# A change to a kernel

A Trainium2 kernel in raw Bass. Each change is traced through the code before it is run; then its result is given, and at the end why.

## The inputs

The reference program's inputs, by name, type and shape:

~~~text
x: float32 [16, 64, 512]
ctx_4096: float32 [16, 64, 512]
fside_Bx32xSxS2_0: float32 [16, 32, 64, 64]
mask_1x1xSxS2_ff0: float32 [1, 1, 64, 64]
mask_BxSxS2_bk0: bool [16, 64, 64]
L0_xattn_q_proj_w: float32 [4096, 512]
L0_xattn_k_proj_w: float32 [1024, 512]
L0_xattn_v_proj_w: float32 [1024, 512]
L0_xattn_o_proj_w: float32 [512, 4096]
L0_xattn_q_norm_w: float32 [128]
L0_xattn_k_norm_w: float32 [128]
L0_ffn_weight: float32 [512, 512]
L0_ffn_bias: float32 [512]
L0_ffn_gate_w: float32 [8, 512]
L0_ffn_in_channel_scale: float32 [8, 512]
L0_ffn_out_channel_scale: float32 [8, 512]
L1_xattn_Wq: float32 [512, 512]
L1_xattn_bq: float32 [512]
L1_xattn_Wk: float32 [512, 512]
L1_xattn_bk: float32 [512]
L1_ffn_W_base: float32 [512, 512]
L1_ffn_b_base: float32 [512]
L1_ffn_enc0: float32 [32, 512]
L1_ffn_enc1: float32 [8, 512]
L1_ffn_coefs0: float32 [3, 512, 32]
L1_ffn_coefs1: float32 [3, 512, 8]
L1_ffn_mask0: bool [3, 512, 32]
L1_ffn_mask1: bool [3, 512, 8]
L2_xattn_Wq: float32 [512, 4096]
L2_xattn_Wk: float32 [512, 4096]
L2_xattn_Wv: float32 [512, 4096]
L2_xattn_Wo: float32 [4096, 512]
L2_ffn_W_base: float32 [512, 512]
L2_ffn_b_base: float32 [512]
L2_ffn_W_gate: float32 [8, 512]
L2_ffn_W_thr: float32 [512]
L2_ffn_b_thr: float32 [1]
L2_ffn_A_w: float32 [8, 16, 512]
L2_ffn_B_w: float32 [8, 512, 16]
L3_xattn_Wq: float32 [512, 4096]
L3_xattn_Wk: float32 [512, 512]
L3_xattn_Wv: float32 [512, 512]
L3_xattn_Wo: float32 [4096, 512]
L3_ffn_W_base: float32 [512, 512]
L3_ffn_b_base: float32 [512]
L3_ffn_W_router: float32 [8, 512]
L3_ffn_A: float32 [8, 16, 512]
L3_ffn_B: float32 [8, 512, 16]
~~~

## The kernel

This version passes the check below. Parts that the changes do not touch are left out, as marked.

~~~python
import math
from contextlib import ExitStack
import concourse.bass as bass
from concourse import mybir
FP32 = mybir.dt.float32
FP16 = mybir.dt.float16
BF16 = mybir.dt.bfloat16
U8 = mybir.dt.uint8
U32 = mybir.dt.uint32
ALU = mybir.AluOpType
ACT = mybir.ActivationFunctionType
AX = mybir.AxisListType
RMAX = bass.bass_isa.ReduceOp.max
P = 128
B, S, D = 16, 64, 512
TOK = B * S
TILES = TOK // P
KC = D // P
HG = 4
GROUPS = 8
UNITS = GROUPS * TILES
SCALE = 1.0 / math.sqrt(P)
EPS = 1e-5
LARGE = 1.0e30
FLOOR = 1.0e25
C_W = 2048.0
C_X = 31.0
C_N = 64.0
E8, R16 = 8, 16
R40 = 40
def at(t, per, plus):
    if isinstance(t, int):
        return per * t + plus
    r, d = t
    return r * (2 * per) + (per * d + plus)
class Signal:
    def __init__(self, sem, base=0):
        self.sem, self.base = sem, base
    def by(self, value):
        if isinstance(value, int):
            value = max(value, 0)
        return self.sem, value + self.base
class Chain:
    def __init__(self, signal):
        self.own, self.sem, self.count, self.base, self.per = signal, signal.sem, 0, 0, 0
    def next(self, t=0):
        self.count += 1
        return self.own.by(at(t, self.per, self.base + self.count) if self.per else self.base + self.count)
    def start_periods(self, first, per):
        self.base, self.per, self.count = self.base + self.count - first * per, per, 0
    def next_period(self, check=True):
        assert not check or self.count == self.per, (self.count, self.per)
        self.count = 0
    def end_periods(self, t):
        self.base, self.per = self.base + self.per * t, 0
def mm3(pe, out, lhs, rhs, first=True, last=True):
    pe.matmul(out, lhs[0], rhs[0], start=first, stop=False)
    pe.matmul(out, lhs[0], rhs[1], start=False, stop=False)
    return pe.matmul(out, lhs[1], rhs[0], start=False, stop=last)
def parity(t):
    return (t if isinstance(t, int) else t[1]) % 2
class Attention:
    CHAIN = {"dve": {0: 0, 2: 16, 3: 8}, "pool": {0: 23, 2: 17, 3: 12}}
# ... lines 64 to 70 stand in the diff
        self.per_slot = {6: [2, 2, 1, 1], 12: [3] * 4, 4: [1] * 4}[self.NT]
        self.pre = ["q", "k", "v"] if layer != 3 else ["k", "v", "q"]
        self.kinds = ["o", "q", "k", "v"] if layer != 3 else ["o", "q"]
        self.NP, self.NK = len(self.pre), len(self.kinds)
        names = ["raw0", "raw1", "w_ss", "w_tot", "w_scale", "w_hi", "w_lo", "misc", "misc_read",
                 "proj", "proj_hi", "proj_lo", "scores", "biased", "top", "exped", "rinv", "probs",
                 "turned", "turned_hi", "turned_lo", "mixed", "mixed_hi", "mixed_lo", "outp", "xadd",
                 "stat", "rstd", "xn", "xt", "xt_hi", "xt_lo", "dve", "pool"]
        names += {0: ["k_tot", "k_rs", "k_n", "k_nhi", "k_nlo", "q_tot", "q_rs"],
                  2: ["bias0", "bias1", "bias_sum", "masks"],
                  3: ["kv", "kv_hi", "kv_lo", "ctx_in", "ctx_hi", "ctx_lo", "kv_scale"]}[layer]
        self.misc_per = self.NK + (6 if layer == 0 else 0)
        slabs = self.NP + 7 * self.NK + 1
        totals = dict.fromkeys(("w_ss", "w_tot", "w_scale", "w_hi", "w_lo"), slabs)
        totals |= {"raw0": 16 * ((slabs + 1) // 2), "raw1": 16 * (slabs // 2), "stat": 1, "rstd": 1}
        totals |= dict.fromkeys(("misc", "misc_read"), self.NP + 7 * self.misc_per + 1 + (6 if layer == 0 else 0))
        totals |= dict.fromkeys(("proj", "proj_hi", "proj_lo"), 16 * self.NT)
        totals |= dict.fromkeys(("xn", "xt", "xt_hi", "xt_lo"), TILES)
        totals |= dict.fromkeys(("scores", "top", "exped", "rinv", "probs", "turned", "turned_hi", "turned_lo",
                                 "mixed", "mixed_hi", "mixed_lo", "outp", "xadd"), UNITS)
        totals |= {"biased": 0 if layer == 3 else UNITS}
        self.s = k.signals(f"a{layer}", names, totals)
    def events(self, t):
        ok = lambda b: t is None or 0 <= 8 * t + b < UNITS
        kinds = {7: 1, 8: 0}.get(t, self.NK)
        out, tile, misc = [], 0, 0
        for slot in range(8):
# ... lines 98 to 142 stand in the diff
                out.append(("tile", todo.pop(0), slot // 4))
        return out
    def periods(self, eng, emit, chain=None, per=0):
        emit(0, self.events(0))
        if chain:
            chain.start_periods(1, per)
        with eng.Fori(0, 3) as r:
            for d in (1, 2):
                emit((r, d), self.events(None))
                if chain:
                    chain.next_period()
        emit(7, self.events(7))
        if chain:
            chain.next_period(False)
        emit(8, self.events(8))
        if chain:
            chain.end_periods(8)
    def group(self, t, b):
        return (parity(t) + b // 8) % 2
    def slab(self, kind, par, part):
        k = self.k
        if kind == "o":
            return k.wo[:, par, part]
        if kind == "q" or self.layer == 2:
            return k.wproj[:, "qkv".index(kind), par, part]
        if self.layer == 0:
            return k.wsmall[:, "qkv".index(kind) - 1, par, part]
        return k.wproj[:, 0, 1, part] if kind == "k" else k.wo[:, 1, part]
    def raw(self, j, kind):
        if self.layer == 0 and kind in "kv":
            return self.k.raw[:, j % 2, 0:512].rearrange("p (c n) -> p c n", c=KC)
        return self.k.raw[:, j % 2, :].rearrange("p (c n) -> p c n", c=KC)
    def xt(self, part, c, lo, n):
        return self.k.xt[:, part, c, lo:lo + n]
    def sp(self, sp):
        k, s = self.k, self.s
        raws = (s["raw0"], s["raw1"])
        def load(kind, g, j, free):
            sp.wait_ge(*s["w_lo"].by(free))
            src = self.dram[kind]
            if kind in "kv" and self.layer == 3:
                src = src[0]
            elif isinstance(g, int):
                src = src[g]
            else:
                src = src[bass.ds(g, 1)].rearrange("o p n -> (o p) n")
            dst = k.raw[:, j % 2, 0:src.shape[-1]]
            sp.dma_start(dst, src).then_inc(raws[j % 2].sem, 16)
        if self.layer == 2:
            sp.dma_start(k.mask_u8[:, :, :], self.dram["mask"]).then_inc(s["masks"].sem, 16)
        for j, kind in enumerate(self.pre):
            load(kind, 0, j, j - 1)
        if self.layer == 3:
            sp.wait_ge(*self.before.by(self.before_count))
            sp.dma_start(k.ctx_in[:, :, :], self.dram["ctx_t"]).then_inc(s["ctx_in"].sem, 16)
        def bias(t, b):
            if isinstance(t, int):
                n = 8 * t + b
                src = self.dram["bias"][n]
                free = n - 1
# ... lines 203 to 208 left out
        def emit(t, events):
            kinds = {7: 1, 8: 0}.get(t, self.NK) if isinstance(t, int) else self.NK
            for slot in range(8):
                if self.layer == 2 and (not isinstance(t, int) or 0 <= 8 * t + slot - 4 < UNITS):
                    bias(t, slot - 4)
                if slot % 2 == 0 and slot // 2 < kinds:
                    n, kind = slot // 2, self.kinds[slot // 2]
# ... lines 216 to 219 left out
    def act(self, act):
# ... lines 221 to 224 left out
        def squares(kind, j, par, raw_count, free=None):
# ... lines 226 to 261 left out
        def emit(t, events):
            for e in events:
                if e[0] == "w_squares":
                    n, kind = e[1], self.kinds[e[1]]
# ... lines 266 to 270 left out
                    else:
                        par, free = 1 - parity(t), (s["proj"], at(t, 2 * self.NT, 0))
# ... lines 273 to 277 left out
                elif e[0] == "w_convert":
                    n, kind = e[1], self.kinds[e[1]]
                    par = parity(t) if kind == "o" else 1 - parity(t)
                    convert(kind, self.NP + n + self.NK * parity(t), par, at(t, self.NK, self.NP + n + 1))
                elif e[0] == "tile":
                    _, m, part = e
                    name = self.tiles[m - self.NT * part]
                    count = at(t, 2 * self.NT, m + 1)
# ... lines 286 to 290 left out
                    if self.layer == 0 and name == "K0":
# ... lines 292 to 296 left out
                        ins.then_inc(s["proj_hi"].sem, 1)
                        continue
                    if self.layer == 0 and name[0] == "Q":
                        if name == "Q0":
# ... lines 301 to 305 left out
                    act.activation(self.dest(name, part, 0), self.shaped(src), ACT.Copy).then_inc(s["proj_hi"].sem, 1)
                elif e[0] == "k_turn":
                    _, misc, part = e
                    act.wait_ge(*s["misc"].by(at(t, self.misc_per, self.NP + misc + 1)))
                    act.activation(k.dest("K0", part, 0), bank[7][:, :], ACT.Copy,
                                   scale=k.wqk[:, 0:1]).then_inc(s["k_nhi"].sem, 1)
                elif e[0] == "q_sum":
                    _, misc, part = e
                    act.wait_ge(*s["misc"].by(at(t, self.misc_per, self.NP + misc + 1)))
                    act.activation(k.qrow[:, :], bank[7][:, :], ACT.Copy).then_inc(s["misc_read"].sem, 1)
                elif e[0] == "scores":
                    b = e[1]
                    act.wait_ge(*s["top"].by(at(t, 8, b + 1)))
                    act.wait_ge(*s["turned"].by(at(t, 8, b - 1)))
                    for h in range(HG):
# ... lines 321 to 349 left out
    def mix_src(self):
        if self.layer == 3:
            return self.k.bank[5][:, :].rearrange("p (b h n) -> p b h n", b=2, h=HG)
        return self.k.bank[5][:, :]
    def mix_dst(self, b, part):
        a = self.k.A[:, b % 2, part, :]
        if self.layer == 3:
            return a.rearrange("p (h b n) -> p b h n", b=2, h=HG)
        return a
    def pe(self, pe):
        k, s, bank = self.k, self.s, self.k.bank
        pe.wait_ge(*self.before.by(self.before_count))
        def w_sum(j, ss_count, free):
            pe.wait_ge(*s["misc_read"].by(free))
            pe.wait_ge(*s["w_ss"].by(ss_count))
            pe.matmul(bank[7][:, 0:1], k.ones[:, :], k.w_ss[:, j % 2:j % 2 + 1],
                      start=True, stop=True).then_inc(s["misc"].sem, 1)
        for j in range(self.NP):
            w_sum(j, j + 1, j)
# ... lines 369 to 377 left out
            pe.wait_ge(*s["ctx_lo"].by(4))
            for m in range(32):
                pe.wait_ge(*s["kv_lo"].by(m - 1))
                for c in range(KC):
                    if m < 16:
                        kvh, q4 = m // 4, m % 4
                        lhs = [self.slab("k", 0, i)[:, c, kvh * P:(kvh + 1) * P] for i in range(2)]
                        rhs = [k.hid[:, i, c, q4 * 4:q4 * 4 + 4, :] for i in range(2)]
                    else:
                        b = m - 16
                        lhs = [k.hid[:, i, c, b, :] for i in range(2)]
                        rhs = [self.slab("v", 0, i)[:, c, :] for i in range(2)]
                    ins = mm3(pe, bank[m % 2][:, :], lhs, rhs, c == 0, c == KC - 1)
                ins.then_inc(s["kv"].sem, 1)
            pe.wait_ge(*s["kv_lo"].by(32))
        def emit(t, events):
            par = parity(t)
            for e in events:
                if e[0] == "w_sum":
                    _, n, misc = e
                    w_sum(self.NP + n + self.NK * par, at(t, self.NK, self.NP + n + 1),
                          at(t, self.misc_per, self.NP + misc))
                elif e[0] == "tile":
                    _, m, part = e
                    name = self.tiles[m - self.NT * part]
                    if m == 0:
                        pe.wait_ge(*s["w_lo"].by(at(t, self.NK, self.NP - (self.layer != 3))))
                    if name == "V0":
                        pe.wait_ge(*s["w_lo"].by(at(t, self.NK, self.NP)))
                    pe.wait_ge(*s["proj_lo"].by(at(t, 2 * self.NT, m - 1)))
                    h = int(name[1])
                    if name[0] in "KV" and self.layer == 0:
                        for tt in range(4):
                            for c in range(KC):
                                lhs = [k.ct[:, i, c, (part * 4 + tt) * P:(part * 4 + tt + 1) * P] for i in range(2)]
                                rhs = [self.slab(name[0].lower(), par, i)[:, c, :] for i in range(2)]
                                ins = mm3(pe, bank[m % 2][:, tt * P:(tt + 1) * P], lhs, rhs, c == 0, c == KC - 1)
                        ins.then_inc(s["proj"].sem, 1)
                        continue
                    for c in range(KC):
                        if name[0] == "V":
                            lhs = [k.ct[:, i, c, (part * 4 + h) * P:(part * 4 + h + 1) * P] for i in range(2)]
                            rhs = [self.slab("v", par, i)[:, c, :] for i in range(2)]
                        else:
                            kind = name[0].lower()
                            lhs = [self.slab(kind, par, i)[:, c, h * P:(h + 1) * P] for i in range(2)]
                            if self.layer == 3:
                                rhs = [k.hid[:, i, c, part * 8:part * 8 + 8, S:2 * S] for i in range(2)]
                            else:
                                src = k.xt if kind == "q" else k.ct
                                rhs = [src[:, i, c, part * 512:(part + 1) * 512] for i in range(2)]
                        ins = mm3(pe, bank[m % 2][:, :], lhs, rhs, c == 0, c == KC - 1)
                    ins.then_inc(s["proj"].sem, 1)
                elif e[0] == "k_turn":
                    _, misc, part = e
                    pe.wait_ge(*s["misc_read"].by(at(t, self.misc_per, self.NP + misc)))
                    pe.wait_ge(*s["k_n"].by(at(t, 2, part + 1)))
                    for tt in range(4):
                        ins = pe.transpose(bank[7][:, tt * P:(tt + 1) * P], k.kraw[:, tt * P:(tt + 1) * P], k.ident[:, :])
                    ins.then_inc(s["misc"].sem, 1)
# ... lines 438 to 444 stand in the diff
                                            start=h + i == 0, stop=h + i == HG)
                    ins.then_inc(s["misc"].sem, 1)
                elif e[0] == "q_turn":
                    _, misc, part = e
                    pe.wait_ge(*s["misc_read"].by(at(t, self.misc_per, self.NP + misc)))
                    for tt in range(4):
                        ins = pe.transpose(bank[7][:, tt * P:(tt + 1) * P], k.qrow[:, tt * P:(tt + 1) * P],
                                           k.ident[:, :])
                    ins.then_inc(s["misc"].sem, 1)
                elif e[0] == "scores":
                    b = e[1]
                    hf, pt = (b // 4) % 2, b % 4
                    pe.wait_ge(*(s["exped"] if self.layer == 3 else s["biased"]).by(at(t, 8, b - 1)))
                    out = bank[2 + b % 2]
                    if b % 4 == 0:
                        need = {0: 5, 2: 8, 3: 4}[self.layer]
                        pe.wait_ge(*s["proj_lo"].by(at(t, 2 * self.NT, self.NT * (b // 4) + need)))
                        if self.layer == 0:
                            pe.wait_ge(*s["k_nlo"].by(at(t, 2, b // 4 + 1)))
                    for j in range(4):
                        if self.layer == 3:
                            b2, hp = j // 2, j % 2
                            lhs = [k.q3[:, i, hf, hp, pt * 2 + b2].rearrange("p h n -> p (h n)") for i in range(2)]
                            rhs = [self.keys3(t, b, i, b2) for i in range(2)]
                        else:
                            kh = 0 if self.layer == 0 else j
                            lhs = [k.Q[:, i, hf, j, pt * P:(pt + 1) * P] for i in range(2)]
                            rhs = [k.K[:, i, hf, kh, pt * P:(pt + 1) * P] for i in range(2)]
                        ins = mm3(pe, out[:, j * P:(j + 1) * P], lhs, rhs)
                    ins.then_inc(s["scores"].sem, 1)
                elif e[0] == "turn":
                    b = e[1]
                    pe.wait_ge(*s["turned_lo"].by(at(t, 8, b)))
                    pe.wait_ge(*s["probs"].by(at(t, 8, b + 1)))
                    for j in range(4):
                        ins = pe.transpose(bank[4][:, j * P:(j + 1) * P], k.E[:, b % 2, j * P:(j + 1) * P], k.ident[:, :])
                    ins.then_inc(s["turned"].sem, 1)
                elif e[0] == "mix":
                    b = e[1]
                    hf, pt = (b // 4) % 2, b % 4
                    pe.wait_ge(*s["mixed_lo"].by(at(t, 8, b)))
                    pe.wait_ge(*s["turned_lo"].by(at(t, 8, b + 1)))
                    if b % 4 == 0 and self.layer != 3:
                        pe.wait_ge(*s["proj_lo"].by(at(t, 2 * self.NT, self.NT * (b // 4) + self.NT)))
                    out = bank[5]
                    pt_ = k.PT[:, b % 2]
                    if self.layer == 0:
                        lhs = [k.V[:, i, hf, 0, pt * P:(pt + 1) * P] for i in range(2)]
                        ins = mm3(pe, out[:, :], lhs, [pt_[:, i, :] for i in range(2)])
                    elif self.layer == 2:
                        for h in range(4):
                            cols = slice(h * P, (h + 1) * P)
                            ins = mm3(pe, out[:, cols], [k.V[:, i, hf, pt, cols] for i in range(2)],
                                      [pt_[:, i, cols] for i in range(2)])
                    else:
                        for b2 in range(2):
                            cols = slice(b2 * 256, (b2 + 1) * 256)
                            ins = mm3(pe, out[:, cols], [self.values3(t, b, i, b2) for i in range(2)],
                                      [pt_[:, i, cols] for i in range(2)])
                    ins.then_inc(s["mixed"].sem, 1)
                elif e[0] == "out":
                    b = e[1]
                    g = self.group(t, b)
                    pe.wait_ge(*s["xadd"].by(at(t, 8, b)))
# ... lines 509 to 530 left out
    def dve(self, dve):
# ... lines 532 to 534 left out
        def total(count):
            dve.wait_ge(*s["misc"].by(count))
        def w_total(j, count):
            dve.wait_ge(*s["misc"].by(count))
# ... lines 539 to 550 left out
            dve.wait_ge(*s["masks"].by(16))
            dve.tensor_scalar(k.mask2[:, :, :], k.mask_u8[:, :, :], -1.0, LARGE, ALU.add, ALU.mult)\
               .then_inc(s["masks"].sem, 1)
        if self.layer == 3:
            dve.wait_ge(*s["kv_scale"].by(1))
            for h in range(4):
                dve.wait_ge(*s["ctx_hi"].by(h + 1))
                dve.scalar_tensor_tensor(out=k.hid_ctx(1, h), in0=k.ctx_in_view(h),
                                         scalar=k.joint[:, 0:1], in1=k.hid_ctx(0, h),
                                         op0=ALU.mult, op1=ALU.subtract).then_inc(s["ctx_lo"].sem, 1)
        dve.wait_ge(*s["rstd"].by(1))
        def norm(t):
            dve.wait_ge(*s["xt"].by(t - 1))
            dve.tensor_scalar(k.Sm[:, t % 2, :], k.x[:, t, :], k.mv[:, t, 0:1], k.rstd[:, t:t + 1],
                              ALU.subtract, ALU.mult).then_inc(s["xn"].sem, 1)
        norm(0)
        for t in range(TILES):
            if t + 1 < TILES:
                norm(t + 1)
            dve.wait_ge(*s["xt_hi"].by(t + 1))
            if self.layer == 3:
                dve.tensor_tensor(k.hid_lat(1, t),
                                  bank[t % 2][:, :].rearrange("p (c b n) -> p c b n", c=KC, b=2),
                                  k.hid_lat(0, t), ALU.subtract).then_inc(s["xt_lo"].sem, 1)
            else:
                dve.tensor_tensor(k.xt[:, 1, :, t * P:(t + 1) * P],
                                  bank[t % 2][:, :].rearrange("p (c n) -> p c n", c=KC),
                                  k.xt[:, 0, :, t * P:(t + 1) * P], ALU.subtract).then_inc(s["xt_lo"].sem, 1)
        if self.layer == 2:
            dve.wait_ge(*s["xt"].by(TILES))
            dve.memset(k.Sm[:, :, :], -LARGE).then_inc(ch.sem, 1)
            dve.wait_ge(*ch.next())
        if self.layer == 3:
            for m in range(32):
                dve.wait_ge(*s["kv_hi"].by(m + 1))
                dve.tensor_tensor(k.kv3(m, 1), bank[m % 2][:, :], k.kv3(m, 0), ALU.subtract).then_inc(s["kv_lo"].sem, 1)
        def emit(t, events):
            par = parity(t)
            for e in events:
                if e[0] == "w_sum":
                    _, n, misc = e
                    w_total(self.NP + n + self.NK * par, at(t, self.misc_per, self.NP + misc + 1))
                elif e[0] == "w_convert":
                    n, kind = e[1], self.kinds[e[1]]
                    low(kind, self.NP + n + self.NK * par, par if kind == "o" else 1 - par,
                        at(t, self.NK, self.NP + n + 1))
                elif e[0] == "tile":
                    _, m, part = e
                    name = self.tiles[m - self.NT * part]
                    dve.wait_ge(*s["proj_hi"].by(at(t, 2 * self.NT, m + 1)))
                    if self.layer == 0 and name == "K0":
                        dve.wait_ge(*s["k_nlo"].by(at(t, 2, part)))
                        dve.tensor_copy(k.kraw[:, :], bank[m % 2][:, :]).then_inc(s["proj_lo"].sem, 1)
                    else:
                        ins = dve.tensor_tensor(self.dest(name, part, 1), self.shaped(bank[m % 2][:, :]),
                                                self.dest(name, part, 0), ALU.subtract)
                        if self.layer == 0 and name[0] == "Q":
                            h = int(name[1])
                            ins = dve.tensor_tensor(k.q_parts[:, 1, h, :], k.qsq[:, h, :], k.q_parts[:, 0, h, :],
                                                    ALU.subtract)
# ... lines 611 to 624 stand in the diff
                    _, misc, part = e
                    dve.wait_ge(*s["k_nhi"].by(at(t, 2, part + 1)))
                    dve.scalar_tensor_tensor(out=k.dest("K0", part, 1), in0=bank[7][:, :], scalar=k.wqk[:, 0:1],
                                             in1=k.dest("K0", part, 0), op0=ALU.mult,
                                             op1=ALU.subtract).then_inc(s["k_nlo"].sem, 1)
                    dve.wait_ge(*s["k_nlo"].by(at(t, 2, part + 1)))
                    dve.tensor_copy(k.peak[:, 5:6], k.peak[:, 4:5]).then_inc(s["misc_read"].sem, 1)
                elif e[0] == "q_turn":
                    _, misc, part = e
                    dve.wait_ge(*s["misc"].by(at(t, self.misc_per, self.NP + misc + 1)))
                    dve.wait_ge(*s["q_rs"].by(at(t, 2, part)))
                    dve.tensor_scalar(k.qtot[:, :].rearrange("p (t h) -> p t h", t=4),
                                      bank[7][:, :].rearrange("p (t n) -> p t n", t=4)[:, :, 0:HG], 1.0 / P, k.eps_q[:, par:par + 1],
                                      ALU.mult, ALU.add).then_inc(s["q_tot"].sem, 1)
                    dve.wait_ge(*s["q_tot"].by(at(t, 2, part + 1)))
                    dve.tensor_copy(k.qtot2[:, :], k.qtot[:, :]).then_inc(s["misc_read"].sem, 1)
                elif e[0] == "scores":
                    b = e[1]
                    i2, g = b % 2, self.group(t, b)
                    pair = b % 8
                    dve.wait_ge(*s["scores"].by(at(t, 8, b + 1)))
                    src = bank[2 + i2]
                    if self.layer == 3:
                        dve.wait_ge(*s["exped"].by(at(t, 8, b - 1)))
                        dve.tensor_reduce(k.nmax[:, i2, :], src[:, :].rearrange("p (h n) -> p h n", h=HG),
                                          AX.X, ALU.max, negate=True).then_inc(ch.sem, 1)
                        dve.wait_ge(*ch.next(t))
                        dve.tensor_scalar(k.nmax2[:, i2, :], k.nmax[:, i2, :], k.qk[:, g:g + 1], None, ALU.mult)\
                           .then_inc(s["top"].sem, 1)
                        continue
                    dve.wait_ge(*s["exped"].by(at(t, 8, b - 1)))
                    if self.layer == 0:
                        if b % 4 == 0:
                            dve.wait_ge(*s["q_rs"].by(at(t, 2, b // 4 + 1)))
                        hf = (b // 4) % 2
                        for h in range(HG):
                            cols = slice(h * P, (h + 1) * P)
                            i = (b % 4) * HG + h
                            ins = dve.scalar_tensor_tensor(out=k.Sm[:, i2, cols], in0=src[:, cols],
                                                           scalar=k.rq[:, hf, i:i + 1], in1=k.mask0[:, :],
                                                           op0=ALU.mult, op1=ALU.add)
                        ins.then_inc(s["biased"].sem, 1)
                    else:
                        dve.wait_ge(*s["bias_sum"].by(at(t, 8, b + 1)))
                        blk = lambda v, q, n: v[q * S:(q + 1) * S, :].rearrange("p (h n) -> p h n", h=HG)[:, :, n]
                        for q in range(2):
                            own = slice(q * S, (q + 1) * S)
                            ins = dve.scalar_tensor_tensor(
                                out=blk(k.Sm[:, i2, :], q, own), in0=blk(src, q, own),
                                scalar=k.qk[own, g:g + 1], in1=blk(k.bias_in[:, i2, :], q, slice(0, S)),
                                op0=ALU.mult, op1=ALU.add)
                        ins.then_inc(s["biased"].sem, 1)
                    dve.wait_ge(*s["biased"].by(at(t, 8, b + 1)))
                    ins = dve.tensor_reduce(k.nmax[:, i2, :], k.Sm[:, i2, :].rearrange("p (h n) -> p h n", h=HG),
                                            AX.X, ALU.max, negate=True)
                    if self.layer == 2:
                        ins.then_inc(ch.sem, 1)
                        dve.wait_ge(*ch.next(t))
                        ins = dve.tensor_scalar(k.nmax[:, i2, :], k.nmax[:, i2, :], FLOOR, None, ALU.min)
                    ins.then_inc(s["top"].sem, 1)
# ... lines 685 to 703 left out
                elif e[0] == "out":
# ... lines 705 to 707 left out
                    dve.scalar_tensor_tensor(out=k.x[:, pair, :], in0=bank[6][:, :], scalar=k.osc[:, g:g + 1],
                                             in1=k.x[:, pair, :], op0=ALU.mult, op1=ALU.add).then_inc(s["xadd"].sem, 1)
        self.periods(dve, emit, ch, self.CHAIN["dve"][self.layer])
    def pool(self, pool):
# ... lines 712 to 714 left out
        def tt(out, a, b, op, t=0, sem=None):
            ins = pool.tensor_tensor(out, a, b, op)
            if sem is None:
                ins.then_inc(ch.sem, 1)
                pool.wait_ge(*ch.next(t))
            else:
                ins.then_inc(sem.sem, 1)
        def scales(kind, j, par, count, t=0):
            pool.wait_ge(*s["misc_read"].by(count))
            i = slice(j % 2, j % 2 + 1)
            tot, sc = k.w_tot[:, i], k.w_scale[:, i]
            kp = slice(par, par + 1)
            inv = k.inv["qkvo".index(kind)][:, kp]
            tt(sc, tot, k.c_mhalf, ALU.pow, t)
            tt(inv, tot, k.c_half, ALU.pow, t)
            tt(inv, inv, k.c_icw, ALU.mult, t)
            last = lambda: tt(sc, sc, k.c_cw, ALU.mult, t, s["w_scale"])
            if self.layer == 0 and kind in "qk":
                tt(k.tmp, sc, k.c_cw, ALU.mult, t)
                if kind == "k":
                    tt(k.tmp, k.tmp, k.s_c[:, 0:1], ALU.mult, t)
                tt(k.tmp, k.tmp, k.tmp, ALU.mult, t)
                tt((k.eps_q if kind == "q" else k.eps_k)[:, kp], k.tmp, k.c_eps, ALU.mult, t)
            if self.layer == 2 and kind == "k":
                tt(k.tmp, inv, k.inv[0][:, kp], ALU.mult, t)
                tt(k.tmp, k.tmp, k.inv_c[:, 0:1], ALU.mult, t)
                tt(k.qk[:, kp], k.tmp, k.c_scale, ALU.mult, t)
            if self.layer == 3 and kind == "q":
                tt(k.tmp, inv, k.inv[1][:, 0:1], ALU.mult, t)
                tt(k.tmp, k.tmp, k.joint[:, 1:2], ALU.mult, t)
                tt(k.tmp, k.tmp, k.joint[:, 1:2], ALU.mult, t)
                tt(k.qk[:, kp], k.tmp, k.c_scale, ALU.mult, t)
            if kind == "o":
                if self.layer == 3:
                    tt(k.tmp, inv, k.inv[2][:, 0:1], ALU.mult, t)
                    tt(k.osc[:, kp], k.tmp, k.joint[:, 1:2], ALU.mult, t)
                else:
                    tt(k.tmp, inv, k.inv[2][:, kp], ALU.mult, t)
                    tt(k.osc[:, kp], k.tmp, k.inv_c[:, 0:1], ALU.mult, t)
            last()
        if self.layer == 3:
            a, b = k.joint[:, 0:1], k.joint[:, 1:2]
            pool.tensor_scalar(a, k.s_c[:, 0:1], 1.0, None, ALU.min).then_inc(ch.sem, 1)
            pool.wait_ge(*ch.next())
            tt(b, a, k.c_mhalf, ALU.pow)
            tt(b, b, b, ALU.mult, 0, s["kv_scale"])
        pool.wait_ge(*s["stat"].by(1))
        if self.layer == 3:
            tt(k.rstd[:, :], k.var[:, :], k.c_mhalf.broadcast_to([P, 8]), ALU.pow)
            tt(k.rstd[:, :], k.rstd[:, :], k.joint[:, 0:1].broadcast_to([P, 8]), ALU.mult, 0, s["rstd"])
        else:
            tt(k.rstd[:, :], k.var[:, :], k.c_mhalf.broadcast_to([P, 8]), ALU.pow, 0, s["rstd"])
        for j, kind in enumerate(self.pre):
            pool.wait_ge(*s["w_lo"].by(j - 1))
            scales(kind, j, 0, j + 1)
        if self.layer == 2:
            pool.wait_ge(*s["masks"].by(17))
        def emit(t, events):
            par = parity(t)
            for e in events:
                if e[0] == "w_sum":
                    _, n, misc = e
                    kind = self.kinds[n]
                    pp = par if kind == "o" else 1 - par
                    pool.wait_ge(*(s["xadd"] if kind == "o" else s["top"]).by(at(t, 8, -7 if kind == "o" else 0)))
                    if kind != "o" and self.layer == 3:
                        pool.wait_ge(*s["exped"].by(at(t, 8, 0)))
                    pool.wait_ge(*s["w_lo"].by(at(t, self.NK, self.NP + n - 1)))
                    scales(kind, self.NP + n + self.NK * par, pp, at(t, self.misc_per, self.NP + misc + 1), t)
                elif e[0] == "k_rms":
                    part = e[1]
                    pool.wait_ge(*s["k_tot"].by(at(t, 2, part + 1)))
                    pool.wait_ge(*s["k_n"].by(at(t, 2, part)))
                    tt(k.krs[:, :], k.ktot[:, :], k.c_mhalf.broadcast_to([P, 4]), ALU.pow, t, s["k_rs"])
                elif e[0] == "q_turn":
                    _, misc, part = e
                    pool.wait_ge(*s["misc_read"].by(at(t, self.misc_per, self.NP + misc + 1)))
                    pool.wait_ge(*s["biased"].by(at(t, 8, 4 * part - 4)))
                    tt(k.rq[:, part, :], k.qtot2[:, :], k.c_mhalf.broadcast_to([P, 16]), ALU.pow, t)
                    tt(k.rq[:, part, :], k.rq[:, part, :], k.kscale[:, 0:1].broadcast_to([P, 16]), ALU.mult, t, s["q_rs"])
                elif e[0] == "scores" and self.layer == 2:
                    b = e[1]
                    i2, pair = b % 2, b % 8
                    pool.wait_ge(*(s["bias0"], s["bias1"])[i2].by(at(t, 64, 16 * (b // 2 + 1))))
                    bias = k.bias_in[:, i2, :].rearrange("p (h n) -> p h n", h=HG)
                    mask = k.mask2[:, pair:pair + 1, :].broadcast_to([P, HG, S])
                    tt(bias, bias, mask, ALU.add, t, s["bias_sum"])
                elif e[0] == "rinv":
                    b = e[1]
                    pool.wait_ge(*s["rinv"].by(at(t, 8, b + 1)))
                    E = k.E[:, b % 2, :].rearrange("p (h n) -> p h n", h=HG)
                    r = k.rinv[:, b % 2, :].rearrange("p (h o) -> p h o", o=1).broadcast_to([P, HG, P])
                    tt(E, E, r, ALU.mult, t, s["probs"])
        self.periods(pool, emit, ch, self.CHAIN["pool"][self.layer])
class Front:
    NAMES = ["stat", "rstd", "xn", "xt", "xt_s", "dve", "pool", "act", "w", "x"]
    def __init__(self, k, name, names, before, before_count, dram):
        self.k, self.dram, self.before, self.before_count = k, dram, before, before_count
        totals = {"stat": 1, "rstd": 1, "xn": TILES, "xt": TILES, "xt_s": TILES, "x": TILES, "xb": TILES}
        self.s = k.signals(name, self.NAMES + names, totals)
    def begin(self, eng):
        eng.wait_ge(*self.before.by(self.before_count))
    def pool_front(self, pool):
        k, s = self.k, self.s
        pool.wait_ge(*s["stat"].by(1))
        pool.tensor_tensor(k.rstd[:, :], k.var[:, :], k.c_mhalf.broadcast_to([P, 8]), ALU.pow).then_inc(s["rstd"].sem, 1)
    def dve_front(self, dve, ch):
        k, s = self.k, self.s
        k.ln_stats(dve, ch, s)
        dve.wait_ge(*s["rstd"].by(1))
        for t in range(TILES):
            dve.tensor_scalar(k.xn[:, t, :], k.x[:, t, :], k.mv[:, t, 0:1], k.rstd[:, t:t + 1],
                              ALU.subtract, ALU.mult).then_inc(s["xn"].sem, 1)
    def pe_front(self, pe):
        k, s = self.k, self.s
        for t in range(TILES):
            pe.wait_ge(*s["xn"].by(t + 1))
            pe.wait_ge(*s["xt_s"].by(t - 1))
            for c in range(KC):
                ins = pe.transpose(k.bank[t % 2][:, c * P:(c + 1) * P], k.xn[:, t, c * P:(c + 1) * P], k.ident[:, :])
            ins.then_inc(s["xt"].sem, 1)
    def act_front(self, act):
        k, s = self.k, self.s
        for t in range(TILES):
            act.wait_ge(*s["xt"].by(t + 1))
            act.activation(k.xtf[:, :, t * P:(t + 1) * P],
                           k.bank[t % 2][:, :].rearrange("p (c n) -> p c n", c=KC), ACT.Copy).then_inc(s["xt_s"].sem, 1)
    def pool_bias(self, pool, bias):
        k, s = self.k, self.s
# ... lines 844 to 848 left out
class BinaryFFN(Front):
    def __init__(self, k, before, count, dram):
        super().__init__(k, "f0", ["xb", "sign", "lg", "top", "ex", "route", "rt", "rt_s", "insc",
# ... lines 852 to 872 left out
    def act(self, act):
# ... lines 874 to 876 left out
        act.wait_ge(*s["top"].by(1))
# ... lines 878 to 954 left out
class NarrowAttention(Front):
    def __init__(self, k, before, count, dram):
        super().__init__(k, "x1", ["proj", "proj_s", "scores", "biased", "top", "ex", "rinv", "probs",
# ... lines 958 to 969 left out
    def pool(self, pool):
# ... lines 971 to 973 left out
        for j in range(2):
            pool.wait_ge(*s["rinv"].by(j + 1))
            E = k.E[:, j, :].rearrange("p (h n) -> p h n", h=HG)
            pool.tensor_tensor(E, E, bc(k.rinv[:, j, :], P), ALU.mult).then_inc(s["probs"].sem, 1)
    def act(self, act):
# ... lines 979 to 991 left out
        for j in range(2):
            act.wait_ge(*s["top"].by(j + 1))
# ... lines 994 to 1001 left out
    def dve(self, dve):
# ... lines 1003 to 1006 left out
        for j in range(2):
            dve.wait_ge(*s["scores"].by(j + 1))
            Sm = k.Sm[:, j, :].rearrange("p (h n) -> p h n", h=HG)
            dve.scalar_tensor_tensor(out=Sm, in0=bank[4 + j][:, :].rearrange("p (h n) -> p h n", h=HG),
                                     scalar=1.0 / math.sqrt(D),
                                     in1=k.blocks[:, :].rearrange("p (o n) -> p o n", o=1).broadcast_to([P, HG, P]),
                                     op0=ALU.mult, op1=ALU.add).then_inc(ch.sem, 1)
            dve.wait_ge(*ch.next())
            dve.tensor_reduce(k.nmax[:, j, :], Sm, AX.X, ALU.max, negate=True).then_inc(s["top"].sem, 1)
# ... lines 1016 to 1126 left out
class AdapterFFN(Front):
    def __init__(self, k, layer, before, count, dram):
        super().__init__(k, f"f{layer}", ["xb", "lg", "top", "ex", "iota", "h", "hw", "ht", "ht_s", "main", "out"],
                         before, count, dram)
        self.layer, self.G = layer, 9 if layer == 2 else 8
# ... lines 1132 to 1144 left out
    def sp(self, sp):
# ... lines 1146 to 1149 left out
        if self.layer == 2:
            loads.append((self.bthr[:, :], d["bthr"].partition_broadcast(P)))
# ... lines 1152 to 1171 left out
    def act(self, act):
# ... lines 1173 to 1175 left out
        act.wait_ge(*s["top"].by(1))
# ... lines 1177 to 1220 left out
    def gates3(self, dve, ch):
# ... lines 1222 to 1236 left out
        dve.tensor_tensor(self.z[:, 0:8], col(m3, 1), col(m3, 0), ALU.subtract).then_inc(s["top"].sem, 1)
# ... lines 1238 to 1310 left out
class Setup:
# ... lines 1312 to 1365 left out
    def pool(self, pool):
# ... lines 1367 to 1371 left out
        for h in range(HG):
# ... lines 1373 to 1401 left out
class Kernel:
    def __init__(self, nc, ctx):
# ... lines 1404 to 1416 left out
        self.Q = h(0, 4096).rearrange("p (i f h n) -> p i f h n", i=2, f=2, h=HG)
        self.q3 = h(0, 4096).rearrange("p (i f g b h n) -> p i f g b h n", i=2, f=2, g=2, b=8, h=2)
        self.K = h(4096, 4096).rearrange("p (i f h n) -> p i f h n", i=2, f=2, h=HG)
        self.V = h(8192, 4096).rearrange("p (i f h n) -> p i f h n", i=2, f=2, h=HG)
# ... lines 1421 to 1425 left out
        self.qsq, self.qrow = self.view(18432, [HG, 512]), self.view(21520, [512])
        self.q_parts = self.arena[:, 22032:24080].bitcast(BF16).rearrange("p (i h n) -> p i h n", i=2, h=HG)
        self.select = sb("select", [P, HG, P], BF16)
# ... lines 1429 to 1451 left out
        self.nmax, self.nmax2, self.rsum, self.rinv = (sb(n, [P, 2, HG]) for n in ("nmax", "nmax2", "rsum", "rinv"))
# ... lines 1453 to 1499 left out
    def softmax8(self, dve, ch, s, lg, f):
# ... lines 1501 to 1505 left out
        dve.tensor_tensor(z3, lg, bc(f.nm[:, :], E8), ALU.add).then_inc(s["top"].sem, 1)
# ... lines 1507 to 1511 left out
def build(nc, d, out):
    with ExitStack() as ctx:
# ... lines 1514 to 1516 left out
        f0 = BinaryFFN(k, a0.s["xadd"], UNITS, d["f0"])
# ... lines 1518 to 1520 left out
        f2 = AdapterFFN(k, 2, a2.s["xadd"], UNITS, d["f2"])
        a3 = Attention(k, 3, d["a3"], f2.s["x"], TILES)
        d["f3"]["out"] = out
        f3 = AdapterFFN(k, 3, a3.s["xadd"], UNITS, d["f3"])
# ... lines 1525 to 1556 left out
def kernel(**inputs):
# ... lines 1558 to 1566 left out
        return nc.dram_tensor(name, a.shape, mybir.dt.from_np(a.dtype), kind="ExternalInput").ap()
# ... lines 1568 to 1577 left out
    d = {
# ... lines 1579 to 1593 left out
        "a2": {"q": dram("a2_q", slabs(i["L2_xattn_Wq"], 512)), "k": dram("a2_k", slabs(i["L2_xattn_Wk"], 512)),
               "v": dram("a2_v", slabs(i["L2_xattn_Wv"], 512)), "o": dram("a2_o", rows(i["L2_xattn_Wo"])),
               "mask": dram("mask2_in", i["mask_BxSxS2_bk0"].reshape(TILES, P, S).transpose(1, 0, 2)),
               "bias": dram("bias2", i["fside_Bx32xSxS2_0"].reshape(TILES, 2, GROUPS, HG, S, S)
                            .transpose(2, 0, 1, 4, 3, 5).reshape(UNITS, P, HG * S))},
# ... lines 1599 to 1622 left out
~~~

## The check

Each version is built for the chip and then run in the instruction-level simulator with its race detector on. The run must end, and the outputs must be finite and agree with the reference within bounds. A version can fail by a data race, a semaphore race, a deadlock, NaN or inf, wrong values, a read of memory that it has not written, or a refusal by the build. The simulator fills memory that was never written with NaN and refuses most reads of bytes that still belong to an earlier tile.

## Change 1, to the kernel above

~~~diff
--- before.py
+++ after.py
@@ -64,7 +64,7 @@
     def __init__(self, k, layer, dram, before, before_count):
         self.k, self.layer, self.dram = k, layer, dram
         self.before, self.before_count = before, before_count
-        self.tiles = {0: ["K0", "Q0", "Q1", "Q2", "Q3", "V0"],
+        self.tiles = {0: ["Q0", "Q1", "Q2", "Q3", "K0", "V0"],
                       2: [f"{w}{h}" for w in "QKV" for h in range(4)],
                       3: [f"Q{h}" for h in range(4)]}[layer]
         self.NT = len(self.tiles)
@@ -98,45 +98,46 @@
             b = slot - 4
             todo = [] if t == 8 else list(range(tile, tile + self.per_slot[slot % 4]))
             tile += len(todo)
-            wide_heads = self.layer != 0 or t == 8
-            third = not wide_heads and slot % 4 == 2
-            last = not wide_heads and slot % 4 == 3
-            weights = slot // 2 < kinds
+            if self.layer == 0:
+                made = {1: 0, 2: 1, 5: 2, 6: 3}.get(slot)
+                squared = {0: 0, 1: 1, 4: 2, 5: 3}.get(slot)
+            else:
+                made = slot // 2 if slot % 2 else None
+                squared = None if slot % 2 else slot // 2
+            made = made if made is not None and made < kinds else None
+            squared = squared if squared is not None and squared < kinds else None
+            normed = slot % 4 if self.layer == 0 and t != 8 else None
             if ok(b):
                 out.append(("scores", b))
-            if slot % 2 and weights and not last:
-                out.append(("w_sum", slot // 2, misc))
+            if made is not None:
+                out.append(("w_sum", made, misc))
                 misc += 1
-            if last:
+            if normed == 3:
                 out.append(("q_turn", misc, slot // 4))
                 misc += 1
-            if not wide_heads and slot % 4 == 1:
-                out.append(("k_rms", slot // 4))
+                out.append(("k_scale", slot // 4))
             if todo:
                 out.append(("tile", todo.pop(0), slot // 4))
-            if third:
-                out.append(("k_turn", misc, slot // 4))
-                misc += 1
             if ok(b):
                 out.append(("rinv", b))
-            if slot % 2 and weights and last:
-                out.append(("w_sum", slot // 2, misc))
-                misc += 1
-            if slot % 2 == 0 and weights:
-                out.append(("w_squares", slot // 2))
+            if squared is not None:
+                out.append(("w_squares", squared))
             if ok(b - 1):
                 out.append(("turn", b - 1))
             if todo:
                 out.append(("tile", todo.pop(0), slot // 4))
+            if normed == 2:
+                out.append(("q_sum", misc, slot // 4))
+                misc += 1
+            if normed == 3:
+                out.append(("k_turn", misc, slot // 4))
+                misc += 1
             if ok(b - 2):
                 out.append(("mix", b - 2))
-            if third:
-                out.append(("q_sum", misc, slot // 4))
-                misc += 1
-            if not wide_heads and slot % 4 == 1:
-                out.append(("k_scale", slot // 4))
-            if slot % 2 and weights:
-                out.append(("w_convert", slot // 2))
+            if normed == 2:
+                out.append(("k_rms", slot // 4))
+            if made is not None:
+                out.append(("w_convert", made))
             if ok(b - 3):
                 out.append(("out", b - 3))
             if todo:
@@ -438,7 +439,7 @@
                 elif e[0] == "q_sum":
                     _, misc, part = e
                     pe.wait_ge(*s["misc_read"].by(at(t, self.misc_per, self.NP + misc)))
-                    pe.wait_ge(*s["proj_lo"].by(at(t, 2 * self.NT, self.NT * part + 5)))
+                    pe.wait_ge(*s["proj_lo"].by(at(t, 2 * self.NT, self.NT * part + HG)))
                     for h in range(HG):
                         for i in range(2):
                             ins = pe.matmul(bank[7][:, :], k.select[:, h, :], k.q_parts[:, i, h, :],
@@ -611,14 +612,14 @@
                         ins.then_inc(s["proj_lo"].sem, 1)
                 elif e[0] == "k_rms":
                     part = e[1]
-                    dve.wait_ge(*s["proj_hi"].by(at(t, 2 * self.NT, self.NT * part + 1)))
+                    dve.wait_ge(*s["proj_hi"].by(at(t, 2 * self.NT, self.NT * part + HG + 1)))
                     dve.wait_ge(*s["k_rs"].by(at(t, 2, part)))
                     dve.tensor_scalar(k.ktot[:, :], k.ksum[:, :], 1.0 / P, k.eps_k[:, par:par + 1],
                                       ALU.mult, ALU.add).then_inc(s["k_tot"].sem, 1)
                 elif e[0] == "k_scale":
                     part = e[1]
                     dve.wait_ge(*s["k_rs"].by(at(t, 2, part + 1)))
-                    dve.wait_ge(*s["proj_lo"].by(at(t, 2 * self.NT, self.NT * part + 1)))
+                    dve.wait_ge(*s["proj_lo"].by(at(t, 2 * self.NT, self.NT * part + HG + 1)))
                     kr = k.kraw[:, :].rearrange("p (t n) -> p t n", t=4)
                     dve.tensor_tensor(kr, kr, bc(k.krs[:, :], P), ALU.mult).then_inc(s["k_n"].sem, 1)
                 elif e[0] == "k_turn":
~~~

### Trace

1. Hunks in order.
 - `self.tiles[0]` becomes Q0..Q3, K0, V0. This alters m for layer 0, hence PSUM banks `m % 2` and counts on `proj`, `proj_hi`, `proj_lo`.
 - `events`: for layer 0, `w_sum` and `w_convert` sit in slots 1, 2, 5, 6 and `w_squares` in 0, 1, 4, 5. `q_turn` then `k_scale` come near the head of slot 3; `q_sum` and `k_rms` are in slot 2, `k_turn` in slot 3. This touches `misc`, bank 7, `w_scale`, `w_hi`, `w_lo`, `top`.
 - PE `q_sum` waits `proj_lo` at `NT * part + HG`.
 - DVE `k_rms` waits `proj_hi` at `NT * part + 5`, and `k_scale` waits `proj_lo` at `NT * part + 5`.

2. Event lists by hand, layer 0, middle period (kinds = 4, per_slot [2,2,1,1]).
 - Slot 0: scores -4, Q0, rinv -4, w_squares 0, turn -5, Q1, mix -6, out -7.
 - Slot 1: scores -3, w_sum 0 (misc 0), Q2, rinv -3, w_squares 1, turn -4, Q3, mix -5, w_convert 0, out -6.
 - Slot 2: scores -2, w_sum 1 (misc 1), K0, rinv -2, turn -3, q_sum (misc 2), mix -4, k_rms, w_convert 1, out -5.
 - Slot 3: scores -1, q_turn (misc 3), k_scale, V0, rinv -1, turn -2, k_turn (misc 4), mix -3, out -4.
 - Slots 4 to 7 repeat with w_sum 2 (misc 5), w_sum 3 (misc 6), q_sum 7, q_turn 8, k_turn 9.
 The total is 10 = `misc_per`. Period 7 gives 1 + 6 = 7, which fits the `misc` total.

3. Do the new tile counts fit? Q0..Q3 raise `proj_lo` to 12t+4 for part 0, and `q_sum` waits 6*part + 4. K0 is m = 4, so its `proj_hi` and `proj_lo` counts are 5, as `k_rms` and `k_scale` wait. Scores at b % 4 == 0 wait `need` 5 = K0 plus the four Q tiles, and `k_nlo` besides. V0 is m = 5 and mix waits `NT * (b // 4) + NT` = 6. These counts agree.

4. Is K0 overwritten too early? DVE's K0 copy waits `k_nlo` at 2t + part. That count comes from k_turn of the previous part, after PE's transposes of `kraw`, since `k_nhi` follows ACT's wait on `misc`. The reuse is closed by `dve.wait_ge(*s["k_nlo"].by(at(t, 2, part)))`. ACT's K0 waits and its Q0 wait are left out, so `ksum` and `q_parts` cannot be fully traced. The middle-period misc positions of q_sum (2, 7) and q_turn (3, 8) equal the former ones.

5. Do the new positions of k_rms, k_scale and k_turn form a cycle by themselves? DVE k_rms raises `k_tot` in slot 2. Pool k_rms in slot 2 raises `k_rs`, DVE k_scale in slot 3 raises `k_n`, and PE k_turn late in slot 3 waits `k_n`. Before that, q_turn needs `misc_read` from q_sum, which ACT raises in slot 2. Each step is later than its source, so there is no cycle here.

6. Weight squares moved earlier: w_squares 1 now precedes w_convert 0. The load for j waits `w_lo` at j - 1, so raw of the other parity can be filled while conversion 0 is pending. The `free` for q, k, v is `proj` at 12t, all tiles of the previous period, which PE issues before slot 0. No circular wait shows. PE's weight waits at m == 0 (4t + 2) and V0 (4t + 3) match the q, k, v conversions of the previous period, still in the order o, q, k, v.

7. Weight sums on Pool: does its gate suit slot 2? The line is `pool.wait_ge(*(s["xadd"] if kind == "o" else s["top"]).by(at(t, 8, -7 if kind == "o" else 0)))`. In w_sum 0 (o, slot 1) it needs xadd >= 8t - 7. The out in slot 0 is b = -7, which brings the count to 8t - 6, so it opens. In w_sum 1 (q) it needs top >= 8t, so unit 8t - 1, which is b = -1, must have its `top`. Scores b = -1 stand at the head of slot 3. The q sum has moved to slot 2.

8. Prologue t = 0: the threshold is 0 and the gate is open. First loop trip, t = (0, 1): at = 0*16 + 8 = 8. DVE in slot 2 finishes scores b = -2, unit 6, so `top` is 7. The eighth increment comes only with DVE's slot 3. Pool stands in slot 2 at w_sum 1 waiting for 8, ahead of `scales("q", ...)`.

9. Can DVE reach slot 3 without Pool? Pool has not run scales for q, so `w_scale` stays at 4 (three pre slabs and o at t = 0) + 3 (q, k, v at t = 0) + 1 (o at t = 1) = 8, and the ninth is missing. DVE in slot 2 reaches `low(kind, ..., at(t, self.NK, self.NP + n + 1))` with count 4 + 3 + 1 + 1 = 9. ACT reaches `convert(..., at(t, self.NK, self.NP + n + 1))`, also with 9. The bodies of `convert` and `low` are left out. By their arguments and the signal chain w_scale, w_hi, w_lo, conversion of slab 9 needs its scale, and that scale is the product of the blocked Pool call.

10. Step 9's tally, written another way: pre 3, t = 0 four slabs, t = 1 o: 8; the numbers agree. So DVE's slot 2 w_convert waits on ACT, ACT on Pool, and Pool on `top` 8 from DVE's slot 3. The Trainium skill's PSUM page says VectorE, ScalarE and GpSimdE queues are strict FIFO, so DVE cannot issue slot 3's scores ahead of the blocked conversion.

11. Could another increment lift `top` to 8? `top` is raised in DVE's scores branch once per unit, and unit 7 needs that branch. No other printed writer of this layer's signal exists. Formerly the q sum stood in slot 3 behind `rinv`, with scores b = -1 ahead of it on DVE, so the gate could open. The kind k sum in slot 5 and v in slot 6 still lie after slot 3. In layers 2 and 3, `made = slot // 2` keeps q in slot 3, and they are safe in that respect.

12. Does a race precede it? The prologue has open gates. Q half 0 is written after PE's matmuls for it, since ACT's hi write needs `proj`. Bank 7 passes through the `misc_read` waits, all printed for PE. Nothing printed gives a race earlier than t = 1, slot 2.

13. Weighing: the circular wait DVE slot 2 conversion, ACT convert, Pool scales, DVE slot 3 top holds on every schedule from the first loop trip of layer 0. It rests on the left-out bodies only for waits that the conversion can hardly lack. The different misc positions at t = 7 come later and stay unjudged. The forecast is a hang in layer 0's first loop period.

Verdict before the run: it deadlocks (chance of passing: 4 in 100).

### Result

The version deadlocked.

~~~text
DeadlockException: Deadlock detected!
simulate(): machine quiescent with 16 timeline(s) still parked — deadlock:
  Core 0: PL waits for DVE, DVE waits for ACT, ACT waits for PL.
  The program has branches, so an instruction said to be still to come may never run.
  Core 0: PL is stuck at I-16993 (RegisterAlu, just before kernel.py:717): top (Sem132) is 7 and must be >= 8. DVE I-3662 (TensorReduce, kernel.py:679) adds 1 on each pass of its loop, and DVE is stuck in that loop at I-3761; 91 more instructions would add to it.
  Core 0: DVE is stuck at I-3761 (TensorScalarPtr, kernel.py:544): w_hi (Sem123) is 8 and must be >= 9. ACT I-818 (Activation, kernel.py:235) adds 1 on each pass 
~~~

## Trying a fix

Steps 7 to 10 found it: PL's `top` 7 below 8 at line 717 is the q gate, and DVE's `w_hi` 8 below 9 the slab 9 conversion. The gate guards `k.qk`, unused in layer 0; a repair needs a count that slot 2 reaches.

~~~diff
--- before.py
+++ after.py
@@ -778,5 +778,6 @@
                     kind = self.kinds[n]
                     pp = par if kind == "o" else 1 - par
-                    pool.wait_ge(*(s["xadd"] if kind == "o" else s["top"]).by(at(t, 8, -7 if kind == "o" else 0)))
+                    need = -7 if kind == "o" else -1 if self.layer == 0 else 0
+                    pool.wait_ge(*(s["xadd"] if kind == "o" else s["top"]).by(at(t, 8, need)))
                     if kind != "o" and self.layer == 3:
                         pool.wait_ge(*s["exped"].by(at(t, 8, 0)))
~~~

At t = (0, 1) the gate asks for `top` 7, which DVE's scores b = -2 supply at the head of slot 2. Layer 0's `eps_q` and `eps_k` columns were last read before Pool's `misc_read` and `k_tot` waits of the previous period, so no overwrite is exposed. Layers 2 and 3 keep their count. The remaining risk is a second fault in ACT's left-out waits on moved `misc` positions at t = 7; it looks smaller than the chance of a pass. Chance of passing: 82 in 100.

The patched version passed the check.

The run confirms that slot 2 can meet a layer 0 gate of 8t - 1, and no second fault appeared; the patched version was not run on a chip. The patch cures the cycle and keeps the change's slots. By the printed lines the lowered gate still orders more than layer 0 needs, since `misc_read` and `k_tot` cover the `eps_q` and `eps_k` columns. Its lower count for k and v was not tested alone.

## Why change 1 failed

The rule comes from the code: no engine passes its own wait, and here the increment that each wait needs stands behind another engine's blocked wait. Before the change, scores b = -1 stood ahead of the q sum in slot 3, so DVE could raise `top` for unit 8t - 1 without Pool's q scale. A chip would hang too, since the same semaphore waits can never be met.

The trace in hindsight. Steps 7 to 9 decided it, and they hold: the gate against what slot 2 has raised, then slab 9 without its scale.

Step 9 rested on the left-out bodies of `convert` and `low`. The message settles DVE's wait on `w_hi` and ACT's wait on Pool; its printed part does not name the semaphore ACT waits for, likely `w_scale`. Steps 4 and 6 left ACT's `ksum` and `q_parts` waits and the earlier `w_squares` unproved, and step 13 left the `misc` positions at t = 7 unjudged. The failing run stopped before t = 7, so it could not settle them in full. The patched version keeps all these placements and met no fault in the check.

To carry over. When an event moves to an earlier slot of a software pipeline, recompute each absolute semaphore threshold it waits on against what the producer has raised by that slot, then check whether the producer waits, directly or through another engine, on the moved event's result before the increment that reaches the threshold.
